# A change to a kernel

A Trainium2 kernel in raw Bass. Each change is traced through the code before it is run; then its result is given, and at the end why.

## The inputs

From the reference program:

~~~python
kernel_name = 'mk_sandwich_d1_jaxref_r8_2a0493'
~~~

The reference program's inputs, by name, type and shape:

~~~text
L0_attn_x: float32 [4, 512, 256]
L0_attn_Wq: float32 [2048, 256]
L0_attn_Wkv: float32 [256, 256]
L0_attn_Wkvh: float32 [32, 256]
L0_attn_Wg: float32 [32, 256]
L0_attn_Wout: float32 [256, 2048]
L0_ffn_router: float32 [256, 8]
L0_ffn_w_up_gate: float32 [8, 256, 352]
L0_ffn_w_down: float32 [8, 176, 256]
L0_ffn_shared_w_up_gate: float32 [256, 1408]
L0_ffn_shared_w_down: float32 [704, 256]
~~~

## The kernel

This version passes the check below. Parts that the changes do not touch are left out, as marked.

~~~python
from contextlib import ExitStack
import numpy as np
import concourse.bass as bass
from concourse import mybir
F32 = mybir.dt.float32
F32R = mybir.dt.float32r
BF16 = mybir.dt.bfloat16
U32 = mybir.dt.uint32
ALU = mybir.AluOpType
ACT = mybir.ActivationFunctionType
AX = mybir.AxisListType
P = 128
# ... lines 13 to 23 left out
def decoder_layer(nc, x, wq, w0, wout, cos_t, sin_t, ident, causal, before, iota8,
                  router, w_up, w_dn, sw_up, sw_dn, out, dims):
    B, SEQ, H, D, E, NE, NS, CAP, HID, SHID = dims
# ... lines 27 to 30 left out
    UNITS = H * B
# ... lines 32 to 57 left out
    inv_dram = nc.dram_tensor("inverse_sums", [UNITS, SEQ], F32).ap()
# ... lines 59 to 62 left out
    with ExitStack() as ctx:
# ... lines 64 to 71 left out
        KB = 1024
# ... lines 73 to 134 left out
        def tables_at(g, at):
            out = []
            for name, shape, dt in (("logit", [TPB, NE], F32), ("top", [TPB, NE], F32), ("top_at", [TPB, NE], U32),
                                    ("top_f", [TPB, NE], F32), ("oh", [2, TPB, NE], F32), ("pos_sb", [TPB, NE], F32),
                                    ("pos_oh", [2, TPB, NE], F32), ("slot", [2, TPB], F32), ("slot_in", [2, TPB], F32)):
# ... lines 140 to 142 left out
        VALUES = R2 + 32 * KB
        KEYS = R1 + 32 * KB
        tables, used = zip(tables_at(0, VALUES + 2 * KB), tables_at(1, KEYS + 4 * KB),
# ... lines 146 to 219 left out
        k_psum, k_swapped, k_cos_ready, k_sin_ready, kt_ready = (
            sem("k_psum"), sem("k_swapped"), sem("k_cos_ready"), sem("k_sin_ready"), sem("kt_ready"))
# ... lines 222 to 261 left out
        LAST_LN = [(b * TPB, (b + 1) * TPB) for b in range(B - 1)] + [(t, t + 2) for t in (TILES - 4, TILES - 2)]
# ... lines 263 to 268 left out
        def back_step(b):
            return H * (b + 1) + 1
# ... lines 271 to 276 left out
        def wo_head(i):
            return i + WO_FIRST if i + WO_FIRST < H else None
# ... lines 279 to 285 left out
        def xg_dst(buf, o):
            return buf[:, :, XG_W:CAP] if o is None else buf[:, o, 0:XG_W]
# ... lines 288 to 293 left out
        ROUTED = 2
        SPARE = S_BANKS.index([1])
        SPARE_AT = 2 * P
        TURN_LOGITS, POSITIONS = 6, 9
        SCATTER_AT = [11, 13, 14, 15, 16, 17, 18, 19]
        def route_step(b):
            return back_step(b) + 13
        def routes(i):
            return [(b, i - route_step(b)) for b in range(ROUTED)]
# ... lines 303 to 306 left out
        def halves(b, n):
            return quarters(ROUTED, 0) + (b - ROUTED) * EO + n
        def scatters_of(b, i):
            at = [route_step(b) + n for n in SCATTER_AT]
            return [m for m in range(2 * TPB) if at[m] == i or (i == UNITS and at[m] >= UNITS)]
# ... lines 312 to 314 left out
        def logit_parts(g):
            return 2 * (g + 1) if g < ROUTED else ROUTED + g + 1
        def group_tiles(g):
            return slice(g * TPB, (g + 1) * TPB)
        def xn2_tile(t):
            b = t // TPB
            return xn2_first[b][:, t % TPB, :] if b < ROUTED else xn2_after[:, t, :]
# ... lines 322 to 335 left out
        def _(sp):
# ... lines 337 to 385 left out
            for i in range(UNITS):
# ... lines 387 to 392 left out
                if i + 5 < UNITS:
# ... lines 394 to 400 left out
                if i + 2 < UNITS:
                    spread_inverse(i + 2)
            sp.wait_ge(proj_psum, UNITS)
# ... lines 404 to 419 left out
            for b in range(ROUTED):
                sp.wait_ge(scattered[b], 2 * TPB * 16)
            sp.wait_ge(scattered[ROUTED], 2 * (TILES - ROUTED * TPB) * 16)
# ... lines 423 to 449 left out
        def _(act):
# ... lines 451 to 482 left out
            def swapped_keys(b):
                act.wait_ge(k_psum, b + 1)
                if b:
                    act.wait_ge(kt_ready, b)
# ... lines 487 to 538 left out
            def x_normed(b, tiles=range(TPB)):
# ... lines 540 to 542 left out
                elif b == 1:
                    act.wait_ge(rows_known, 1)
                    act.wait_ge(o_psum, 2 * H)
                else:
                    act.wait_ge(q_psum, UNITS)
# ... lines 548 to 614 left out
            for i in range(UNITS):
                if i + 3 < UNITS:
                    swap_q(i + 3)
                first_turned(i)
                if i and wo_head(i - 1) is not None:
                    head_of_wo(wo_head(i - 1))
# ... lines 621 to 626 left out
                if i + 3 < UNITS:
                    head_of_keys(i + 3)
                if wq_head(i) is not None:
                    head_of_wq(wq_head(i), wq_head(i) + 1)
                if i == UNITS - 1:
                    turned_head(ROUTED)
                for b, n in routes(i):
                    if -2 <= n < 2:
                        x_normed(b, [n + 2])
                if i + 2 < UNITS:
                    exps(i + 2, [0])
                if i + 3 < UNITS:
# ... lines 639 to 641 left out
                if i + 2 < UNITS:
                    exps(i + 2, [1, 2])
                if i == UNITS - 2:
                    x_normed(ROUTED)
                head_of_output(i)
                for b, n in routes(i):
                    if 0 <= n < 4:
                        head_of_quarter(b, n)
                    elif 4 <= n < 6:
# ... lines 651 to 656 left out
            logits_copied(ROUTED)
# ... lines 658 to 711 left out
        def _(pe):
# ... lines 713 to 740 left out
            def values(b):
                if b == 3:
                    pe.wait_ge(gate_copied, 4)
                for t in range(TPB):
                    ts = slice(b * SEQ + t * P, b * SEQ + (t + 1) * P)
                    ins = three_pass(pe, ps[VALUE_BANK[b]][:, t * P:(t + 1) * P], lambda o: xt_hi[:, o, ts],
                                     lambda o: xt_lo[:, o, ts], lambda o: w0_hi[:, o, P:2 * P], lambda o: w0_lo[:, o, P:2 * P])
# ... lines 748 to 803 left out
            def weigh_values(i):
                n = min(i + 4, UNITS)
# ... lines 806 to 832 left out
            def turn(b):
                pe.wait_ge(xn2_ready, (b + 1) * TPB)
                if b == ROUTED:
                    pe.wait_ge(exp_ready, 3 * UNITS)
# ... lines 837 to 848 left out
            def half_of_logits(b, half):
                pe.wait_ge(xt_lo_ready, quarters(b, 2 * half + 2))
                ts = slice(b * SEQ + half * 2 * P, b * SEQ + (half + 1) * 2 * P)
                three_pass(pe, ps_s[SPARE][0:32, SPARE_AT:SPARE_AT + 2 * P], lambda o: rt_hi[:, o, :],
                           lambda o: rt_lo[:, o, :], lambda o: xt_hi[:, o, ts], lambda o: xt_lo[:, o, ts]).then_inc(logit_psum, 1)
            def spare_free(i):
                for b, n in routes(i):
                    if 0 < n <= 4:
                        pe.wait_ge(xt_lo_ready, quarters(b, n))
                    elif 4 < n <= 6:
                        pe.wait_ge(logit_copied, 2 * b + n - 4)
                    elif n == TURN_LOGITS + 1:
                        pe.wait_ge(token_taken, b + 1)
                    elif n == POSITIONS + 1:
                        pe.wait_ge(pos_taken, b + 1)
            def route_piece(i):
                spare_free(i)
                for b, n in routes(i):
                    if 0 <= n < 10 and i + 2 < UNITS:
# ... lines 868 to 870 left out
                    elif 4 <= n < 6:
                        half_of_logits(b, n - 4)
                    elif n == TURN_LOGITS:
                        turn_logits(b)
                    elif n == POSITIONS:
# ... lines 876 to 920 left out
            for i in range(UNITS):
                if i:
                    turn_probs(i, [0, 1])
                if i + 2 < UNITS:
# ... lines 925 to 927 left out
                if i + 2 < UNITS:
                    scores(i + 2, [2])
                if i == UNITS - 1:
                    turn(ROUTED)
# ... lines 932 to 939 left out
                if i + 4 < UNITS:
                    queries(i + 4)
            gather_output(UNITS - 1)
# ... lines 943 to 967 left out
            logits(ROUTED)
            shared_up(0, [0])
            pe.wait_ge(y_taken, 2 * B)
            turn_logits(ROUTED)
            shared_up(0, range(1, SH))
            positions(ROUTED)
            shared_up(1)
            pe.wait_ge(sdn_in, 16 * len(RUNS))
            pe.wait_ge(pos_taken, ROUTED + 1)
# ... lines 977 to 1010 left out
            def expert_down(e):
                pe.wait_ge(dn_ready, e + 1)
                for k, (t0, n) in enumerate(YO_BANKS):
# ... lines 1014 to 1016 left out
                    for q in range(n):
                        ts = slice((t0 + q) * P, (t0 + q + 1) * P)
                        dst = ps[6 + k % 2][:, q * E:(q + 1) * E]
                        pe.matmul(dst, hid_hi[:, ts], dn_hi, start=True, stop=False)
                        pe.matmul(dst, hid_hi[:, ts], dn_lo, start=False, stop=False)
                        pe.matmul(dst, hid_lo[:, ts], dn_hi, start=False, stop=False)
                        pe.matmul(dst, hid2_both[0:LO + H2, ts], dn2_both[0:LO + H2, :], start=False, stop=False)
                        ins = pe.matmul(dst, hid2_both[0:LO + H2, ts], dn2_lo[0:LO + H2, :], start=False, stop=True)
# ... lines 1025 to 1050 left out
        def _(dve):
# ... lines 1052 to 1063 left out
            def stats_of_x(b):
                ts = slice(b * TPB, (b + 1) * TPB)
# ... lines 1066 to 1073 left out
                if b:
                    done(ins)
                    dve.tensor_scalar(neg_mean[:, ts], mv[:, ts, 0], -1.0, None, ALU.mult)
                    dve.tensor_scalar(var_eps[:, ts], mv[:, ts, 1], EPS, None, ALU.add).then_inc(var_ready, 1)
# ... lines 1078 to 1090 left out
            def cos_of_keys(b):
                if b:
                    dve.wait_ge(kt_ready, b)
                dve.wait_ge(k_swapped, b + 1)
                dve.scalar_tensor_tensor(k_cos[:], ps[KEY_BANK[b]][:], -SCALE, cos_sb, ALU.mult, ALU.mult) \
                    .then_inc(k_cos_ready, 1)
# ... lines 1097 to 1111 left out
            def cos_q(i):
                dve.wait_ge(q_swapped, i + 1)
                dve.tensor_tensor(q_cos[:], ps_qo[:], cos_sb, ALU.mult).then_inc(q_cos_ready, 1)
            def maxima(i, groups=range(3)):
                for k in groups:
                    dve.wait_ge(s_psum, 3 * i + (k + 1))
                    for nt in S_BANKS[k]:
                        bank, at = s_slot(nt)
                        s_ = ps_s[bank][:, at:at + P * (nt + 1)]
                        ins = dve.tensor_tensor_reduce(s_, s_, causal_row[:, (NT - 1 - nt) * P:], 1.0, BIG, ALU.add, ALU.min,
                                                       neg_max[:, i % 2, nt:nt + 1])
                    ins.then_inc(max_ready, 1)
            def rest_turned(i):
                col = batch(i) * H + head(i)
                if i >= 2:
                    dve.wait_ge(o_psum, i - 1)
                for k in (1, 2):
                    dve.wait_ge(pt_psum, 3 * i + (k + 1))
                    for mt in PT_BANKS[k]:
                        bank, at = pt_slot(mt)
                        w = SEQ - mt * P
                        ins = dve.tensor_scalar(pt[:, i % 2, COL_AT[mt]:COL_AT[mt] + w], ps_pt[bank][:, at:at + w],
                                                vcol[:, mt, col:col + 1], None, ALU.mult)
                    ins.then_inc(pt_rest_ready, 1)
            def rest_of_keys(i):
                dve.wait_ge(kh_hi_ready, i + 1 - PLAIN)
                dve.tensor_tensor(k_lo[:, i % 2, :], kh_row[:, i % 2, :], k_hi[:, i % 2, :].bitcast(F32), ALU.subtract) \
                    .then_inc(kh_ready, 1)
            def divide_output(i):
                dve.wait_ge(o_psum, i + 1)
                dve.wait_ge(inv_row_in[i % 2], 16 * (i // 2 + 1))
                if i:
                    dve.wait_ge(o_lo_ready, i)
                dve.tensor_tensor(o_t[:], ps_qo[:], inv_row[:, i % 2, :], ALU.mult).then_inc(o_ready, 1)
            def inverses(i):
                dve.wait_ge(exp_ready, 3 * i + 3)
                if i >= 2:
                    dve.wait_ge(inv_stored[i % 2], 16 * (i // 2))
                done(dve.reciprocal(row_inv[:, i % 2, :, 0], row_sum[:, i % 2, :]))
                dve.transpose(inv_t[:, i % 2, :, :].rearrange("p t c -> p (t c)"),
                              row_inv[:, i % 2, :, :].rearrange("p t c -> p (t c)")).then_inc(inv_ready, 1)
            def rest_of_wo(h):
                dve.wait_ge(wo_hi_ready, h + 1)
                dve.tensor_tensor(wo_lo[:, h, :], wo_raw[:, h, :], wo_hi[:, h, :].bitcast(F32), ALU.subtract) \
                    .then_inc(wo_ready, 1)
            def take_back(b):
                dve.wait_ge(proj_psum, H * (b + 1))
                for half in range(2):
                    dve.tensor_copy(y_back[:, half, tok(b)], ps_acc[half][:]).then_inc(y_taken, 1)
            def tile_stats(t0, t1, src):
                for t in range(t0, t1):
                    ins = dve.bn_stats(stats[:, t, :], src(t))
                done(ins)
            def mean_and_var(t0, t1):
                for t in range(t0, t1):
                    ins = dve.bn_aggr(mv[:, t, :], stats[:, t, :])
                return ins
            def variances(b):
                t0, t1 = b * TPB, (b + 1) * TPB
                done(mean_and_var(t0, t1))
                dve.tensor_scalar(var_eps[:, t0:t1], mv[:, t0:t1, 1], EPS, None, ALU.add).then_inc(var2_ready, 1)
            def stats_of_y(b):
                dve.wait_ge(y_taken, 2 * (b + 1))
                tile_stats(b * TPB, (b + 1) * TPB, lambda t: y_tile(b, t - b * TPB))
            def normalize_y(b, t):
                dve.wait_ge(rstd2_ready, 2 * b + 1)
                g = b * TPB + t
                dve.tensor_scalar(y_tile(b, t), y_tile(b, t), mv[:, g, 0:1], rstd[:, g:g + 1],
                                  ALU.subtract, ALU.mult).then_inc(y_n_ready, 1)
            def stats_of_x2(b):
                dve.wait_ge(x2_ready, 2 * b + (2 if b < B - 1 else 1))
                tile_stats(b * TPB, (b + 1) * TPB, lambda t: x_sb[:, t, :])
            def shift_of(ts, shift):
                dve.scalar_tensor_tensor(shift[:, ts], mv[:, ts, 0], -1.0, rstd[:, ts], ALU.mult, ALU.mult) \
                    .then_inc(shift_ready, 1)
            def scale_x2(b):
                dve.wait_ge(rstd2_ready, 2 * b + 2)
                shift_of(slice(b * TPB, (b + 1) * TPB), shift)
            def rest_of_turned(b):
                for o in range(EO):
                    dve.wait_ge(xt_hi_ready, halves(b, o + 1))
                    dve.tensor_tensor(xt_lo[:, o, tok(b)], ps[turn_bank(b, o)][:], xt_hi[:, o, tok(b)].bitcast(F32),
                                      ALU.subtract).then_inc(xt_lo_ready, 1)
            def split_shared(n):
                sw_hi, sw_lo = sw_hl[n]
                dve.wait_ge(sw_in, 16 * EO * RUNS_IN[n])
                dve.tensor_copy(sw_hi, sw_raw[n]).then_inc(sw_split_hi, 1)
                dve.wait_ge(sw_split_hi, n + 1)
                dve.tensor_tensor(sw_lo, sw_raw[n], sw_hi.bitcast(F32), ALU.subtract).then_inc(sw_split, 1)
            def first_scaled_keys(i):
                dve.wait_ge(kh_row_in[i], 16)
                dve.wait_ge(kt_ready, 1)
                dve.tensor_tensor(kh[:, i, :], kt[:, tok(0)], kh_row[:, i, :], ALU.mult).then_inc(kh_ready, 1)
            def rest_of_quarter(b, n):
                o, t = quarter(n)
                dve.wait_ge(xt_hi_ready, quarters(b, n + 1))
                at = b * SEQ + t * P
                dve.tensor_tensor(xt_lo[:, o, at:at + 2 * P], ps_s[SPARE][:, SPARE_AT:SPARE_AT + 2 * P],
                                  xt_hi[:, o, at:at + 2 * P].bitcast(F32), ALU.subtract).then_inc(xt_lo_ready, 1)
            def best_experts(g):
                logit, top, top_at = tables[g][0:3]
                dve.wait_ge(token_psum, g + 1)
                bank, at = TOKEN_AT[g]
                turned = ps[bank][:, at:at + TPB * 32].rearrange("p (t c) -> p t c", t=TPB)
                done(dve.tensor_copy(logit[:], turned[:, :, 0:NE]))
                dve.sem_inc(token_taken, 1)
                for t in range(TPB):
                    ins = dve.max(top[:, t, :], logit[:, t, :])
                done(ins)
                for t in range(TPB):
                    ins = dve.max_index(top_at[:, t, :], top[:, t, :], logit[:, t, :])
                done(ins)
            def choose(g):
                logit, top, top_at, top_f, oh = tables[g][0:5]
                ins = dve.tensor_tensor(gap[:, group_tiles(g)], top[:, :, 1], top[:, :, 0], ALU.subtract)
                if g == B - 1:
                    ins.then_inc(gap_ready, 1)
                done(dve.tensor_copy(top_f[:], top_at[:]))
                for k in range(2):
                    ins = dve.tensor_tensor(oh[:, k, :, :], iota_sb[:].unsqueeze(1).to_broadcast([P, TPB, NE]),
                                            top_f[:, :, k:k + 1].to_broadcast([P, TPB, NE]), ALU.is_equal)
                done(ins)
                done(dve.tensor_tensor(chosen[g][:].rearrange("p e t -> p t e"), oh[:, 0, :, :], oh[:, 1, :, :], ALU.add))
                ins = dve.tensor_tensor_scan(counts[g][:].rearrange("p e t -> p (e t)"),
                                             same_expert[:].rearrange("p e t -> p (e t)"),
                                             chosen[g][:].rearrange("p e t -> p (e t)"), 0.0, ALU.mult, ALU.add)
                if g:
                    done(ins)
                    ins = dve.tensor_tensor(counts[g][:], counts[g][:],
                                            counts[g - 1][:, :, TPB - 1:TPB].to_broadcast([P, NE, TPB]), ALU.add)
                ins.then_inc(chosen_ready, 1)
            def find_slots(g):
                top_f, oh, pos_sb, pos_oh, slot, slot_in = tables[g][3:]
                ts = group_tiles(g)
                dve.wait_ge(pos_psum, g + 1)
                done(dve.tensor_copy(pos_sb[:].rearrange("p t e -> p e t"),
                                     ps[TOKEN_AT[g][0]][:, POS_AT:POS_AT + TPB * NE].rearrange("p (e t) -> p e t", e=NE)))
                dve.sem_inc(pos_taken, 1)
                for k in range(2):
                    ins = dve.tensor_tensor(pos_oh[:, k, :, :], oh[:, k, :, :], pos_sb[:], ALU.mult)
                done(ins)
                done(dve.tensor_reduce(pos[:, :, ts], pos_oh[:], AX.X, ALU.add))
                expert_of = top_f[:, :, 0:2].rearrange("p t k -> p k t")
                dve.scalar_tensor_tensor(slot[:], expert_of, float(CAP), pos[:, :, ts], ALU.mult, ALU.add)
                done(dve.tensor_scalar(keep[:, :, ts], pos[:, :, ts], float(CAP), None, ALU.is_lt))
                done(dve.scalar_tensor_tensor(slot_in[:], keep[:, :, ts], -SKIP, slot[:], ALU.mult, ALU.add))
                dve.tensor_scalar(at_in[:, :, ts], slot_in[:], SKIP, None, ALU.add).then_inc(slots_ready, 1)
                done(dve.tensor_scalar(pos[:, :, ts], pos[:, :, ts], float(CAP - 1), None, ALU.min))
                dve.scalar_tensor_tensor(at_out[:, :, ts], expert_of, float(CAP), pos[:, :, ts], ALU.mult, ALU.add) \
                    .then_inc(rows_known, 1)
            stats_of_x(0)
            normalize_first()
            rest_of(0)
            stats_of_x(1)
            products_of_gates(0)
            dve.wait_ge(rope_in, 32)
            scaled_gates(0)
            sums_of_gates(0)
            cos_of_keys(0)
            rest_of(1)
            cos_q(0)
            stats_of_x(2)
            first_scaled_keys(0)
            cos_of_keys(1)
            stats_of_x(3)
            dve.wait_ge(consts_made, 1)
            maxima(0)
            cos_q(1)
            first_scaled_keys(1)
            rest_of(2)
            cos_q(2)
            cos_of_keys(2)
            inverses(0)
            rest_of_keys(2)
            maxima(1)
            rest_of(3)
            dve.wait_ge(vcol_ready, 1)
            for h in range(WO_FIRST):
                rest_of_wo(h)
            for i in range(UNITS):
                if i == 3:
                    products_of_gates(1)
                if i == 4:
                    scaled_gates(1)
                if i == 5:
                    sums_of_gates(1)
# ... lines 1298 to 1306 stand in the diff
                        variances(b)
                    if 3 <= n < 3 + TPB:
                        normalize_y(b, n - 3)
                    if n == 8:
                        stats_of_x2(b)
                    if n == 11:
                        scale_x2(b)
                for b, n in routes(i):
                    if 1 <= n < 5:
                        rest_of_quarter(b, n - 1)
                    elif n == TURN_LOGITS + 1:
                        if b:
                            dve.wait_ge(kh_scaled, 3 * H - PLAIN)
                        best_experts(b)
                    elif n == TURN_LOGITS + 2:
# ... lines 1322 to 1343 stand in the diff
                    dve.wait_ge(scattered[0], 2 * TPB * 16)
                    split_shared(0)
            def shared_hidden(j, tiles=range(SH)):
                for i in tiles:
                    w, n = SHW[j // B][i], SHG[j // B][i]
                    ups = ps[2 * i + 1][0:w, :] if n == 2 else ps[2 * i][w:2 * w, :]
                    dve.wait_ge(s_silu, j * SH + i + 1)
                    dve.wait_ge(s_psum_g, sh_products(j, i, n))
                    dve.tensor_tensor(s_hid[0:w, j % 2, i, :], s_sg[0:w, i, :], ups, ALU.mult).then_inc(s_hid_ready, 1)
            def shared_sum(j, halves=range(2)):
                for half in halves:
                    dve.wait_ge(sy_psum, 2 * j + half + 1)
                    t = (j % B) * TPB + 2 * half
                    dst = y_sb[:, t:t + 2, :].rearrange("p t e -> p (t e)")
                    dve.tensor_tensor(dst, ps[6 + half][:], dst, ALU.add).then_inc(sy_taken, 1)
            take_back(B - 1)
            stats_of_y(B - 1)
            variances(B - 1)
            for t in range(TPB):
                normalize_y(B - 1, t)
            best_experts(ROUTED)
            choose(ROUTED)
            dve.wait_ge(scattered[1], 2 * TPB * 16)
            shared_hidden(0, [0, 1])
            find_slots(ROUTED)
            shared_hidden(0, range(2, SH))
            dve.wait_ge(y_n_ready, TPB * B)
            done(dve.tensor_tensor(x_sb[:, (B - 1) * TPB:, :].rearrange("p (o t) e -> p o (t e)", o=EO),
                                   x_sb[:, (B - 1) * TPB:, :].rearrange("p (o t) e -> p o (t e)", o=EO),
                                   y_back[:, :, tok(B - 1)], ALU.add))
            dve.sem_inc(x2_ready, 1)
            stats_of_x2(B - 1)
            variances(B - 1)
            shared_hidden(1, [0, 1])
            scale_x2(B - 1)
            shared_hidden(1, range(2, SH))
            rest_of_turned(B - 1)
            shared_hidden(2, [0])
            best_experts(B - 1)
            choose(B - 1)
            shared_hidden(2, range(1, SH))
            find_slots(B - 1)
            shared_hidden(3)
            dve.wait_ge(egap_ready, 1)
            done(dve.tensor_scalar(den[:], egap[:], 1.0, None, ALU.add))
            done(dve.reciprocal(cw[:, 0, :], den[:]))
            done(dve.tensor_tensor(cw[:, 1, :], cw[:, 0, :], egap[:], ALU.mult))
            done(dve.tensor_tensor(cw[:], cw[:], keep[:], ALU.mult))
            def expert_rest(e):
                for k, (bank, o) in enumerate(XG_BANKS):
                    dve.wait_ge(xg_hi_ready, 3 * e + (k + 1))
                    dve.tensor_tensor(xg_dst(xg_lo, o), xg_src(bank), xg_dst(xg_hi, o).bitcast(F32),
                                      ALU.subtract).then_inc(xg_ready, 1)
            def expert_steps(e0, last):
                for r in range(2):
                    e = e0 + r
                    for c in range(2):
                        m = 2 * e + c
                        cs = slice(c * HC, (c + 1) * HC)
                        dve.wait_ge(silu_ready, 2 * m + 1)
                        dve.wait_ge(gu_psum, 3 * m + 2)
                        dve.tensor_tensor(hid[:, c, :], sg[:, c, :], ps[4][:, 0:HC], ALU.mult).then_inc(gu_free, 1)
                        dve.wait_ge(gu_free, 2 * m + 3)
                        dve.tensor_copy(hid_hi[:, cs], hid[:, c, :]).then_inc(hid_hi_ready, 1)
                        dve.wait_ge(hid_hi_ready, 2 * m + 1)
                        dve.tensor_tensor(hid_lo[:, cs], hid[:, c, :], hid_hi[:, cs].bitcast(F32),
                                          ALU.subtract).then_inc(hid_ready, 1)
                        dve.wait_ge(silu_ready, 2 * m + 2)
                        dve.tensor_tensor(hid2[0:H2, c, :], sg2[0:H2, c, :], ps[5][64:64 + H2, 0:HC],
                                          ALU.mult).then_inc(gu_free, 1)
                        dve.wait_ge(gu_free, 2 * m + 4)
                        dve.tensor_copy(hid2_both[0:H2, cs], hid2[0:H2, c, :]).then_inc(hid_hi_ready, 1)
                        dve.wait_ge(hid_hi_ready, 2 * m + 2)
                        dve.tensor_tensor(hid2_both[LO:LO + H2, cs], hid2[0:H2, c, :],
                                          hid2_both[0:H2, cs].bitcast(F32), ALU.subtract).then_inc(hid_ready, 1)
                    if not (last and r == 1):
                        expert_rest(e + 1)
            dve.sem_inc(gu_free, 2)
            dve.memset(dn2_lo[0:LO + H2, :].bitcast(F32), 0.0).then_inc(pad_ready, 1)
            dve.memset(hid2_both[32:LO, :].bitcast(F32), 0.0).then_inc(pad_ready, 1)
            dve.wait_ge(pad_ready, 2)
            expert_rest(0)
            with dve.Fori(0, NE // 2 - 1) as pair:
                expert_steps(pair * 2, False)
            expert_steps(NE - 2, True)
            split_shared(1)
            def routed_sum(pair):
                for k in range(2):
                    for t in range(2 * pair, 2 * pair + 2):
                        g = 4 * pair + 2 * k + t % 2
                        dve.wait_ge(got_in[g % GR], 16 * (g // GR + 1))
                        if k == 1:
                            dve.wait_ge(got_used, g - 1)
                        dve.scalar_tensor_tensor(y_sb[:, t, :], got[:, g % GR, :], cw[:, k, t:t + 1], y_sb[:, t, :],
                                                 ALU.mult, ALU.add).then_inc(got_used, 1)
                dve.wait_ge(got_used, 4 * (pair + 1))
            def piece_stats(n):
                t0, t1 = LAST_LN[n]
                dve.wait_ge(sy_taken, 2 * B + t1 // 2)
                tile_stats(t0, t1, lambda t: y_sb[:, t, :])
                mean_and_var(t0, t1).then_inc(var2_ready, 1)
            def piece_scale(n):
                ts = slice(*LAST_LN[n])
                dve.wait_ge(std2_ready, n + 1)
                done(dve.reciprocal(rstd[:, ts], std[:, ts]))
                shift_of(ts, out_shift)
            def add_x(t0, t1):
                for t in range(t0, t1):
                    dve.wait_ge(out_normed, t + 1)
                    dve.tensor_tensor(y_sb[:, t, :], x_sb[:, t, :], y_sb[:, t, :], ALU.add).then_inc(out_ready["dve"], 1)
            shared_hidden(B)
            for b in range(B - 1):
                shared_hidden(B + b + 1)
                for half in range(2):
                    routed_sum(2 * b + half)
                shared_sum(B + b)
                if b == B - 2:
                    for half in range(2):
                        routed_sum(2 * (B - 1) + half)
                piece_stats(b)
                piece_scale(b)
                if b < B - 2:
                    add_x(b * TPB, (b + 1) * TPB)
            for half in range(2):
# ... lines 1468 to 1472 left out
        def _(pool):
# ... lines 1474 to 1484 left out
            def inverse_std(b):
                ts = slice(b * TPB, (b + 1) * TPB)
                pool.wait_ge(var_ready, b + 1)
                pool.tensor_tensor(rstd[:, ts], var_eps[:, ts], neg_half[:], ALU.pow).then_inc(rstd_ready, 1)
                pool.wait_ge(rstd_ready, b)
                pool.tensor_tensor(shift[:, ts], neg_mean[:, ts], rstd[:, ts], ALU.mult).then_inc(xshift_ready, 1)
# ... lines 1491 to 1498 left out
            def roped_keys(b):
# ... lines 1500 to 1503 left out
                pool.tensor_tensor(kt[:, tok(b)], k_cos[:], k_sw[:], ALU.add).then_inc(kt_ready, 1)
# ... lines 1505 to 1531 left out
            def inverse_std2(b, k):
                pool.wait_ge(var2_ready, 2 * b + k + 1)
                ts = slice(b * TPB, (b + 1) * TPB)
                pool.tensor_tensor(rstd[:, ts], var_eps[:, ts], neg_half[:], ALU.pow).then_inc(rstd2_ready, 1)
            def scatter(b, m):
                t, k = b * TPB + m // 2, m % 2
                pool.indirect_dma_start(
                    xg_dram[:, :], bass.IndirectOffsetOnAxis(ap=at_in[:, k, t:t + 1], axis=0), xn2_tile(t),
                    None, bounds_check=NE * CAP - 1, oob_is_err=False).then_inc(scattered[min(b, ROUTED)], 16)
# ... lines 1541 to 1565 left out
            for i in range(UNITS):
                if i:
                    rest_of_output(i - 1)
                if i + 3 < UNITS:
# ... lines 1570 to 1572 left out
                if i == 0:
                    roped_keys(B - 1)
                    pool.wait_ge(kt_ready, B)
                for b in range(B - 1):
                    n = i - back_step(b)
# ... lines 1578 to 1581 left out
                for b in range(ROUTED):
                    scatters(b, i)
                if i + 3 < UNITS:
                    rest_of_queries(i + 3)
                if i and wq_head(i - 1) is not None:
                    rest_of_wq(wq_head(i - 1), wq_head(i - 1) + 1)
            rest_of_output(UNITS - 1)
            for b in range(ROUTED):
                scatters(b, UNITS)
            inverse_std2(B - 1, 0)
            for b in range(ROUTED, B):
                pool.wait_ge(slots_ready, b + 1)
                for m in range(2 * TPB):
                    if b == ROUTED and m == TPB:
# ... lines 1596 to 1617 left out
            pool.wait_ge(scattered[ROUTED], 2 * (TILES - ROUTED * TPB) * 16)
# ... lines 1619 to 1631 left out
def kernel(**inputs):
# ... lines 1633 to 1639 left out
    B, SEQ, E = x.shape
    D = wkv.shape[0] // 2
    H = wq.shape[0] // D
# ... lines 1643 to 1694 left out
~~~

## The check

Each version is built for the chip and then run in the instruction-level simulator with its race detector on. The run must end, and the outputs must be finite and agree with the reference within bounds. A version can fail by a data race, a semaphore race, a deadlock, NaN or inf, wrong values, a read of memory that it has not written, or a refusal by the build. The simulator fills memory that was never written with NaN and refuses most reads of bytes that still belong to an earlier tile.

## Change 1, to the kernel above

~~~diff
--- before.py
+++ after.py
@@ -1298,9 +1298,26 @@
                 if i + 1 < UNITS:
                     inverses(i + 1)
                 for b in range(B - 1):
+                    if i == back_step(b):
+                        take_back(b)
+                if i > 1 and wo_head(i - 2) is not None:
+                    rest_of_wo(wo_head(i - 2))
+                if i + 3 < UNITS:
+                    cos_q(i + 3)
+                rest_turned(i)
+                if i == 0:
+                    cos_of_keys(B - 1)
+                if i + 2 < UNITS:
+                    maxima(i + 2)
+                if i == UNITS - 1:
+                    rest_of_turned(ROUTED)
+                divide_output(i)
+                if i == 0:
+                    dve.wait_ge(kt_ready, B)
+                if i + 3 < UNITS:
+                    rest_of_keys(i + 3)
+                for b in range(B - 1):
                     n = i - back_step(b)
-                    if n == 0:
-                        take_back(b)
                     if n == 1:
                         stats_of_y(b)
                     if n == 2 or n == 9:
@@ -1322,22 +1339,6 @@
                         choose(b)
                     elif n == POSITIONS + 1:
                         find_slots(b)
-                if i > 1 and wo_head(i - 2) is not None:
-                    rest_of_wo(wo_head(i - 2))
-                if i + 3 < UNITS:
-                    cos_q(i + 3)
-                rest_turned(i)
-                if i == 0:
-                    cos_of_keys(B - 1)
-                if i + 2 < UNITS:
-                    maxima(i + 2)
-                if i == UNITS - 1:
-                    rest_of_turned(ROUTED)
-                divide_output(i)
-                if i == 0:
-                    dve.wait_ge(kt_ready, B)
-                if i + 3 < UNITS:
-                    rest_of_keys(i + 3)
                 if i == UNITS - 3:
                     dve.wait_ge(q_psum, UNITS)
                     dve.wait_ge(kh_ready, UNITS)
~~~

### Trace

1. Hunks in order.
   - Hunk 1 leaves `take_back(b)` at the head of each DVE trip. Right after it come `rest_of_wo`, `cos_q(i+3)`, `rest_turned(i)`, `cos_of_keys(B-1)`, `maxima(i+2)`, `rest_of_turned(ROUTED)`, `divide_output(i)`, the `kt_ready` wait and `rest_of_keys(i+3)`. They touch `ps_qo`, `ps_pt`, `ps_s`, `pt`, `o_t`, `k_lo`, with waits on `pt_psum`, `s_psum`, `o_psum`.
   - Hunk 2 deletes those lines from behind the side work. LayerNorm steps, `rest_of_quarter`, `best_experts`, `choose` and `find_slots` now come last in the trip. No operand, shape or count changes.

2. Sizes. `if b == 3` fits B = 4. `SCATTER_AT` ends at 19 and `i == UNITS` collects the leftovers. H = 16 fits: UNITS = 64, `back_step(0)` = 17, `route_step(0)` = 30, `route_step(1)` = 46, and 46 + 19 = 65. With H = 8, batch 1 would start at 30 of 32 trips and never reach `POSITIONS + 1`. H = 16 is used below.

3. Trip 0: no side work is active and the main calls keep their order. Nothing changes.

4. Trip 17: `take_back(0)` waits `proj_psum` 16 and still runs first. Trip 18 runs `stats_of_y(0)` later, on `y_back` that is already written. The increments of `y_taken` do not move, so a PE wait on the accumulators sees no difference.

5. Trip 28: does ACT starve? ACT runs `x_normed(0,[0])` at n = -2, before `exps(30,[0])`. It plausibly needs `shift_ready` from `scale_x2(0)`, which DVE runs at n = 11, the same trip. DVE now first needs `q_swapped` 31, `pt_psum` 87, `s_psum` 93, `o_psum` 29 and `kh_hi_ready` for unit 31. On ACT, `swap_q(31)`, `first_turned(28)` and `head_of_keys(31)` all precede `x_normed`, and unit 29's exponentials were issued in trip 27. No cycle shows in the printed lines.

6. Trip 31, the second trip of batch 0's routing (n = 1). On PE, `spare_free(31)` holds `pe.wait_ge(xt_lo_ready, quarters(b, n))`, i.e. quarter 0 fully split. The only source of that increment is `rest_of_quarter(0, 0)`, which DVE runs at `1 <= n < 5`, in the same trip 31. Before the change it stood ahead of `rest_turned(31)`. Now DVE must first pass `pt_psum` 95 and 96, `s_psum` 102 in `maxima(33)`, and `o_psum` 32 in `divide_output(31)`.

7. Can PE give those values before it reaches `spare_free(31)`? The call of `route_piece` is in omitted lines. The loop prints `scores(i + 2, [2])` under its own `if i + 2 < UNITS`, after omitted lines, so the exact call position is not visible.

8. What the bank demands: quarters are kept in `ps_s[SPARE][:, SPARE_AT:...]`, the bank that also holds score row nt = 1. PE writes quarter 0 in trip 30. ACT reads it in `head_of_quarter` after `exps(32,[1,2])`, and DVE reads it in `rest_of_quarter`. The Trainium skill's PSUM page says two engines on one bank and quadrant at once collide even on disjoint columns. So PE must not write row 1 of `scores(33)` there until DVE has read quarter 0. The printed wait for that read in this phase is the one in `spare_free(31)`, so it has to stand before the spare-bank part of `scores(33)`.

9. With that order the cycle is closed. PE in trip 31 waits for `xt_lo_ready` before writing the spare group of `scores(33)`. DVE in trip 31 waits in `maxima(33)` for `s_psum` 100 to 102, which needs all three groups, before the `rest_of_quarter(0,0)` that would raise `xt_lo_ready`. PE runs its queue in order, and DVE is strict FIFO, so neither skips ahead. Even a call after the scores but before `weigh_values(31)` would close a cycle through `o_psum` 32.

10. Same shape elsewhere: at n = 7 PE waits `token_taken` and DVE raises it in `best_experts` of that trip. At n = 10 it is `pos_taken` from `find_slots`. At n = 2 to 4 the quarters repeat it. All of these moved behind `maxima(i+2)`.

11. Tail: at i = 63 there is no `maxima(65)`, and b = 1 has n = 17, so no routing wait applies. `rest_of_turned(ROUTED)` uses `halves`, after all quarters either way. The memory accesses are unchanged, and DVE still executes them with their own waits, so no race or unwritten read is seen.

12. Weighing: the first fault expected is at trip 31, PE waiting on `xt_lo_ready` while DVE waits on `s_psum`, on every schedule. The residual doubt is the unseen position of `route_piece`. The forecast is a deadlock.

Verdict before the run: it deadlocks (chance of passing: 8 in 100).

### Result

The version deadlocked.

~~~text
DeadlockException: Deadlock detected!
simulate(): machine quiescent with 10 timeline(s) still parked — deadlock:
  Core 0: DVE waits for PE, PE waits for DVE.
  The program has branches, so an instruction said to be still to come may never run.
  Core 0: DVE is stuck at I-9479 (CustomDveAnt, kernel.py:1121): s_psum (Sem160) is 101 and must be >= 102. PE I-5347 (Matmult, kernel.py:782) would add 1, but comes 6 instructions after I-5339, where PE is stuck; 90 more instructions would add to it.
  Core 0: PE is stuck at I-5339 (EventSemaphore, just before kernel.py:847): xt_lo_ready (Sem132) is 8 and must be >= 9. DVE I-9487 (TensorTensor, kernel.py:1209) would add 1, but comes 5 instructions after I-9479, where DVE is stuck; 11 more instructions would add to it.
  Core 0: PL is stuck at I-11550 (TensorTensor, kernel.py:1526): o_hi_ready (Sem173) is 31 and must be >= 32. ACT I-1823 (TensorCopy, kernel.py:538) would add 1, but comes 3 instructions after I-1819, where ACT is stuck; 32 more instructions would add to it.
  Core 0: SP is stuck at I-477 (DMACopy, kernel.py:360): kh_ready (Sem159) is 34 and must be >= 35. DVE I-9485 (TensorTensor, kernel.py:1138) would add 1, but comes 4 
~~~

## Trying a fix

Step 9 found it: `xt_lo_ready` 8 of 9 is `spare_free(31)`, and `s_psum` 101 of 102 is `maxima(33)`, group 2. Step 10's `token_taken` and `pos_taken` need the same cure: every spare-bank release must precede `maxima(i + 2)`. `choose` frees no bank and stays behind.

~~~diff
--- before.py
+++ after.py
@@ -1308,4 +1308,13 @@
                 if i == 0:
                     cos_of_keys(B - 1)
+                for b, n in routes(i):
+                    if 1 <= n < 5:
+                        rest_of_quarter(b, n - 1)
+                    elif n == TURN_LOGITS + 1:
+                        if b:
+                            dve.wait_ge(kh_scaled, 3 * H - PLAIN)
+                        best_experts(b)
+                    elif n == POSITIONS + 1:
+                        find_slots(b)
                 if i + 2 < UNITS:
                     maxima(i + 2)
@@ -1330,14 +1339,6 @@
                         scale_x2(b)
                 for b, n in routes(i):
-                    if 1 <= n < 5:
-                        rest_of_quarter(b, n - 1)
-                    elif n == TURN_LOGITS + 1:
-                        if b:
-                            dve.wait_ge(kh_scaled, 3 * H - PLAIN)
-                        best_experts(b)
-                    elif n == TURN_LOGITS + 2:
+                    if n == TURN_LOGITS + 2:
                         choose(b)
-                    elif n == POSITIONS + 1:
-                        find_slots(b)
                 if i == UNITS - 3:
                     dve.wait_ge(q_psum, UNITS)
~~~

DVE now frees the spare columns before it waits for the scores behind them. The run passed `rest_turned(31)` with PE parked, so that call may stay ahead. `choose` ends in trip n = 8; PE likely needs it at n = 9, and trip 30's `divide_output` was passed before PE's wait in trip 31. Semaphore counts are unchanged. The LayerNorm steps of batches 1 and 2, still late, were not reached; batch 0's were passed. Chance of passing: 88 in 100.

The patched version passed the check.

The run confirms that the cycle is gone and that the late LayerNorm steps and `choose` pass; the patched version was not run on a chip. The patch cures the fault. It puts `best_experts` and `find_slots` whole ahead of `maxima(i + 2)`, though each frees PE by its first copy and `sem_inc`; the arithmetic after them could likely stay late. That every release must precede `maxima(i + 2)` is stricter than the reported cycle asks: DVE had passed the first two groups of `maxima(33)` with PE parked, so there a release ahead of the wait for the third group would do. No run tested a release placed between the second and third groups of `maxima(i + 2)`.

## Why change 1 failed

In-order issue against semaphore waits decides the case. The Trainium skill gives DVE a strict FIFO queue and keeps PE matmuls in program order, so a chip would hang too (not run). Before the change, the routing block stood ahead of `rest_turned(i)` and `maxima(i + 2)`, so DVE released PE before waiting on it.

The trace in hindsight. Steps 6 and 9 decided it. Step 5 is false where it says "`q_swapped` 31": `cos_q(31)` waits for 32. Its conclusion is unaffected. Steps 7 to 9 inferred the position of `route_piece`, whose call is in left-out lines, from the bank rule. The count of 101 supports that: two groups of `scores(33)` were done, and the third stood behind the PE wait. The message names that wait only as just before line 847, which is left out; that it is the one in `spare_free(31)` is inferred from its semaphore and count. H = 16, inferred in step 2, fits the reported counts. Step 10's later cycles on `token_taken` and `pos_taken` were not reached. The patched version raises both before `maxima(i + 2)`, so it does not test them.

To carry over. When side work is moved behind the main calls of a loop trip, list each semaphore it raises and check whether another engine, directly or through a third, waits for it before producing what those main calls wait for.
